# Embedding lookups, pairwise feature dot products and a three-layer MLP

A Trainium2 kernel in raw Bass, and a series of changes to it. Each change is traced through the code, then its result is given.

The kernel runs 2048 samples in four chunks of 512, each split into two windows of two 128-sample tiles. Pool gathers 18 features' rows by indirect DMA and PE transposes them, while 8 features are looked up by one-hot matmuls against tables held in SBUF as a rounded part and a remainder. ACT moves both into `xt`; PE then forms the dot products of every pair of the 27 features in PSUM, DVE packs them through `zs` into `packed`, and PE and ACT carry them through the MLP to `h1[0:1, 0, :]`, which SP sends out. While the tables load, the seven `raw` views borrow the bytes of `h1`, `zt`, `w1` and `w2`. Each engine has its own stream, and all order between them comes from counted semaphores.

## The inputs

The reference program's inputs, by name, type and shape:

~~~text
r_dense_x: float32 [2048, 128]
ids: int32 [2048, 26]
tbl_0: float32 [12500, 128]
tbl_1: float32 [1250, 128]
tbl_2: float32 [12500, 128]
tbl_3: float32 [125000, 128]
tbl_4: float32 [12500, 128]
tbl_5: float32 [12500, 128]
tbl_6: float32 [1000, 128]
tbl_7: float32 [12500, 128]
tbl_8: float32 [1000, 128]
tbl_9: float32 [1250, 128]
tbl_10: float32 [12500, 128]
tbl_11: float32 [1000, 128]
tbl_12: float32 [1000, 128]
tbl_13: float32 [1000, 128]
tbl_14: float32 [1000, 128]
tbl_15: float32 [1250, 128]
tbl_16: float32 [1250, 128]
tbl_17: float32 [1250, 128]
tbl_18: float32 [1250, 128]
tbl_19: float32 [1250, 128]
tbl_20: float32 [1250, 128]
tbl_21: float32 [1000, 128]
tbl_22: float32 [1000, 128]
tbl_23: float32 [1250, 128]
tbl_24: float32 [1000, 128]
tbl_25: float32 [1000, 128]
W_top1: float32 [479, 512]
b_top1: float32 [512]
W_top2: float32 [512, 256]
b_top2: float32 [256]
W_top3: float32 [256, 1]
~~~

## The kernel

This version passes the check below.

~~~python
from contextlib import ExitStack
import numpy as np
import concourse.bass as bass
from concourse import mybir
from concourse.alu_op_type import AluOpType as ALU
ACT = mybir.ActivationFunctionType
F32 = mybir.dt.float32
F32R = mybir.dt.float32r
I32 = mybir.dt.int32
P = 128
B = 2048
D = 128
F = 26
TILES = B // P
CT = 4
CS = CT * P
CHUNKS = TILES // CT
WT = 2
WINDOWS = CT // WT
Q = 32
QUADS = P // Q
ONE_HOT = [6, 8, 11, 12, 13, 14, 21, 22]
GATHERED = [f for f in range(F) if f not in ONE_HOT]
NO, NG = len(ONE_HOT), len(GATHERED)
ROWS = 1000
KT = 8
RP = ROWS // KT
DENSE = 26
ORDER = GATHERED + [DENSE] + ONE_HOT
NF = F + 1
GROUP = 4
GROUPS = [list(range(g, min(g + GROUP, NG))) for g in range(0, NG, GROUP)]
NGR = len(GROUPS)
GS = NF - 1
PK = (NF - 1) // 2
PAIRS = PK * NF
ZT = [(s, min(P, PAIRS - s)) for s in range(0, PAIRS, P)]
NZ = len(ZT)
H1, H2 = 512, 256
T1, T2 = H1 // P, H2 // P
MLP_USES = T1 + T2 + 1
RING = 8
UNITS = NO * KT
HALF = NO // 2
assert UNITS % RING == 0 and PAIRS == NF * (NF - 1) // 2
W0_USES = [("L", 0), ("L", 1), ("T", 0, 0), ("L", 2), ("T", 0, 1), ("L", 3), ("T", 0, 2), ("L", 4), ("T", 0, 3),
           ("L", 5), ("T", 0, 4), ("L", 6), ("T", 1, 0), ("L", 7), ("T", 1, 1), ("T", 1, 2), ("T", 1, 3), ("T", 1, 4)]
W1_USES = [("T", t, g) for t in range(WT, CT) for g in range(NGR)]
USES = W0_USES + W1_USES
NU = len(USES)
USE = {u: i for i, u in enumerate(USES)}
assert NU == NO + CT * NGR and NU % 2 == 0
def build(nc, t_, out):
    ctx = ExitStack()
    with ctx:
        def sb(name, shape, dt=F32):
            return ctx.enter_context(nc.sbuf_tensor(name, shape, dt))
        def pb(name, shape):
            return ctx.enter_context(nc.psum_tensor(name, shape, F32))
        def sem(name):
            return ctx.enter_context(nc.semaphore(name))
        gather_ids = sb("gather_ids", [P, TILES, NG], I32)
        rows = [sb(f"rows{t}", [P, NG, D]) for t in range(WT)]
        xt = sb("xt", [P, CS, NF])
        dense_x = sb("dense_x", [P, CS])
        ids = sb("ids", [P, NO, CS], I32)
        ids_from = ids[:, :, :].bitcast(F32)
        onehot = sb("onehot", [P, RING, CS], F32R)
        table = sb("table", [P, NO, 2, KT, D], F32R)
        first_i = sb("first_i", [P, 1], I32)
        first = sb("first", [P, 1])
        ident = sb("ident", [P, P])
        lower = sb("lower", [P, PK, PK])
        zs = sb("zs", [P, GS, Q])
        packed = [sb(f"packed{t}", [P, PK, NF]) for t in range(WT)]
        zt = sb("zt", [P, NZ + 1, CS])
        h1 = sb("h1", [P, T1, CS])
        h2 = zt
        w1 = sb("w1", [P, NZ + 1, H1])
        w2 = sb("w2", [P, T1, H2])
        cols = sb("cols", [P, T1 + T2 + T2])
        raw = [b[:, a:a + n, :].rearrange("p a s -> p (a s)").rearrange("p (k d) -> p k d", k=KT)
               for b, a, n in ((h1, 0, 2), (h1, 2, 2), (zt, 0, 2), (zt, 2, 2), (w1, 0, 2), (w1, 2, 2), (w2, 0, T1))]
        RAWS = len(raw)
        ps_tr = [pb(f"ps_tr{i}", [P, 512]) for i in range(2)]
        ps_gram = [pb(f"ps_gram{t}", [P, Q, Q]) for t in range(WT)]
        ps_mlp = pb("ps_mlp", [P, CS])
        ps_zt = pb("ps_zt", [P, CS])
        s_gids = sem("s_gids")
        s_ids = sem("s_ids")
        s_from = sem("s_from")
        s_densex = sem("s_densex")
        s_densez = sem("s_densez")
        s_rows = [[sem(f"s_rows{t}_{g}") for g in range(NGR)] for t in range(WT)]
        s_raw = [sem(f"s_raw{j}") for j in range(NO)]
        s_w = sem("s_w")
        s_cols = sem("s_cols")
        s_out = sem("s_out")
        s_ident = sem("s_ident")
        s_const = sem("s_const")
        s_first = sem("s_first")
        s_high = sem("s_high")
        s_low = sem("s_low")
        s_unit = sem("s_unit")
        s_unit_used = sem("s_unit_used")
        s_tr = sem("s_tr")
        s_evac = sem("s_evac")
        s_xdense = sem("s_xdense")
        s_gram = sem("s_gram")
        s_zero = sem("s_zero")
        s_zs = sem("s_zs")
        s_pack1 = sem("s_pack1")
        s_packed = sem("s_packed")
        s_ztps = sem("s_ztps")
        s_zt = sem("s_zt")
        s_mlp = sem("s_mlp")
        s_act = sem("s_act")
        s_carrier = {e: sem(f"s_carrier_{e}") for e in ("dve", "pool", "sp")}
        def later(c, t=0):
            return t > 0 or not isinstance(c, int) or c > 0
        def bank(what):
            return ps_tr[USE[what] % 2]
        def mlp_bank(n):
            return (ps_mlp, ps_zt)[n % 2]
        block = ctx.enter_context(nc.Block())
        @block.sync
        def _(sp):
            def load_ids(c):
                sp.dma_start(ids[:, :, :].rearrange("p a s -> p (a s)"),
                             t_["ids_onehot"][bass.ds(c, 1), :].to_broadcast([P, NO * CS])).then_inc(s_ids, 16)
            def load_dense_x(c):
                sp.dma_start(dense_x[:, :], t_["dense"][:, bass.ds(c * CS, CS)]).then_inc(s_densex, 16)
            def load_dense_z(c):
                sp.dma_start(zt[:, NZ, :], t_["dense"][:, bass.ds(c * CS, CS)]).then_inc(s_densez, 16)
            def send_y(c):
                sp.wait_ge(s_act, (c + 1) * MLP_USES)
                sp.sem_inc(s_carrier["sp"], 1)
                sp.dma_start(out.rearrange("(a n) o -> a (n o)", a=CHUNKS)[bass.ds(c, 1), :], h1[0:1, 0, :]
                             ).then_inc(s_out, 16)
            sp.dma_start(gather_ids[:, :, :], t_["ids_gather"].rearrange("p (t f) -> p t f", t=TILES)).then_inc(s_gids, 16)
            for j, f in enumerate(ONE_HOT):
                if j >= RAWS:
                    sp.wait_ge(s_low, j - RAWS + 1)
                sp.dma_start(raw[j % RAWS][0:RP, :, :], t_[f"tbl_{f}"].rearrange("(p k) d -> p k d", k=KT)
                             ).then_inc(s_raw[j], 16)
                if j == 0:
                    load_ids(0)
                    sp.dma_start(cols[:, :], t_["cols"]).then_inc(s_cols, 16)
                    load_dense_x(0)
            full = sum(n == P for _, n in ZT)
            sp.wait_ge(s_low, NO)
            sp.dma_start(w1[:, 0:full, :], t_["w1"][0:full * P, :].rearrange("(k p) n -> p k n", p=P)).then_inc(s_w, 16)
            sp.dma_start(w1[0:ZT[-1][1], full, :], t_["w1"][full * P:PAIRS, :]).then_inc(s_w, 16)
            sp.dma_start(w1[:, NZ, :], t_["w1"][PAIRS:PAIRS + D, :]).then_inc(s_w, 16)
            sp.dma_start(w2[:, :, :], t_["W_top2"].rearrange("(k p) n -> p k n", p=P)).then_inc(s_w, 16)
            load_dense_z(0)
            def ahead(c):
                sp.wait_ge(s_unit, (c + 1) * UNITS)
                sp.sem_inc(s_carrier["sp"], 1)
                load_ids(c + 1)
                sp.wait_ge(s_xdense, c + 1)
                sp.sem_inc(s_carrier["sp"], 1)
                load_dense_x(c + 1)
            def behind(c):
                sp.wait_ge(s_mlp, (c - 1) * MLP_USES + T1)
                sp.sem_inc(s_carrier["sp"], 1)
                load_dense_z(c)
                send_y(c - 1)
            ahead(0)
            with sp.Fori(1, CHUNKS - 1) as c:
                ahead(c)
                behind(c)
            behind(CHUNKS - 1)
            send_y(CHUNKS - 1)
            sp.wait_ge(s_out, 16 * CHUNKS)
        @block.gpsimd
        def _(pool):
            def gather(c, w):
                for t in range(w * WT, (w + 1) * WT):
                    for r, f in enumerate(GATHERED):
                        pool.indirect_dma_start(
                            rows[t % WT][:, r, :], None, t_[f"tbl_{f}"],
                            bass.IndirectOffsetOnAxis(ap=gather_ids[:, c * CT + t, r:r + 1], axis=0)
                        ).then_inc(s_rows[t % WT][r // GROUP], 16)
            pool.iota(first_i[:, :], pattern=[[0, 1]], base=0, channel_multiplier=-KT).then_inc(s_const, 1)
            pool.memset(ident[:, :], 0.0).then_inc(s_ident, 1)
            pool.memset(lower[:, :, :], 1.0).then_inc(s_const, 1)
            pool.wait_ge(s_ident, 1)
            pool.affine_select(out=ident[:, :], in_=ident[:, :], compare_op=ALU.not_equal, fill=1.0,
                               base=0, pattern=[[-1, P]], channel_multiplier=1).then_inc(s_ident, 1)
            pool.wait_ge(s_const, 2)
            pool.affine_select(out=lower[:, :, :], in_=lower[:, :, :], compare_op=ALU.is_gt, fill=0.0,
                               base=1, pattern=[[1, PK], [-1, PK]], channel_multiplier=0).then_inc(s_const, 1)
            pool.wait_ge(s_gids, 16)
            for c in range(CHUNKS):
                for w in range(WINDOWS):
                    if c + w > 0:
                        pool.wait_ge(s_tr, (c * WINDOWS + w) * WT * NGR)
                        pool.wait_ge(s_gram, (c * WINDOWS + w) * WT)
                        pool.sem_inc(s_carrier["pool"], 1)
                    gather(c, w)
        @block.vector
        def _(dve):
            def make_units(c, lo, hi):
                for u in range(lo, hi):
                    j, k = divmod(u, KT)
                    if later(c):
                        dve.wait_ge(s_unit_used, (c - 1) * UNITS + (UNITS + u - RING + 1))
                    elif u >= RING:
                        dve.wait_ge(s_unit_used, u - RING + 1)
                    nc.vector.tensor_scalar(onehot[0:RP, u % RING, :], ids_from[0:RP, j, :],
                                            float(k), None, ALU.is_equal).then_inc(s_unit, 1)
            def units_start(c):
                dve.wait_ge(s_from, (c + 1) * 2)
                make_units(c, 0, RING)
            def pack(c, t):
                dve.wait_ge(s_gram, c * CT + (t + 1))
                if later(c, t):
                    dve.wait_ge(s_packed, c * CT + t)
                    dve.sem_inc(s_carrier["dve"], 1)
                nc.vector.transpose(zs[:, :, :], ps_gram[t % WT][:, :, 0:GS].rearrange("p s g -> p g s")).then_inc(s_zs, 1)
                dve.wait_ge(s_zs, c * CT + (t + 1))
                if later(c) or t >= WT:
                    dve.wait_ge(s_ztps, c * CT + (t - WT + 1))
                nc.vector.tensor_copy(packed[t % WT][:, :, :], zs[:, GS - 1:GS - 1 - PK:-1, NF - 1::-1][:, :, 0:NF]
                                      ).then_inc(s_pack1, 1)
                dve.wait_ge(s_pack1, c * CT + (t + 1))
                dve.sem_inc(s_carrier["dve"], 1)
                nc.vector.copy_predicated(packed[t % WT][:, :, 0:PK], lower[:, :, :].bitcast(I32), zs[:, 0:PK, 0:PK]
                                          ).then_inc(s_packed, 1)
            for t in range(WT):
                nc.vector.memset(ps_gram[t][:, :, :], 0.0).then_inc(s_zero, 1)
            dve.wait_ge(s_const, 1)
            nc.vector.tensor_copy(first[:, :], first_i[:, :]).then_inc(s_first, 1)
            for j in range(NO):
                dve.wait_ge(s_high, j + 1)
                nc.vector.tensor_tensor(table[0:RP, j, 1, :, :], raw[j % RAWS][0:RP, :, :],
                                        table[0:RP, j, 0, :, :].bitcast(F32), ALU.subtract).then_inc(s_low, 1)
                if j == 0:
                    dve.wait_ge(s_from, 1)
                if j == HALF:
                    dve.wait_ge(s_from, 2)
                make_units(0, j * KT, (j + 1) * KT)
            dve.wait_ge(s_const, 3)
            def rest(c, more):
                for t in range(WT):
                    pack(c, t)
                if more:
                    units_start(c + 1)
                for t in range(WT, CT):
                    pack(c, t)
            rest(0, True)
            with dve.Fori(1, CHUNKS - 1) as c:
                make_units(c, RING, UNITS)
                rest(c, True)
            make_units(CHUNKS - 1, RING, UNITS)
            rest(CHUNKS - 1, False)
        @block.scalar
        def _(act):
            def high(j):
                act.wait_ge(s_raw[j], 16)
                nc.scalar.copy(table[0:RP, j, 0, :, :], raw[j % RAWS][0:RP, :, :]).then_inc(s_high, 1)
            def shift_ids(c, h):
                if h == 0:
                    act.wait_ge(s_ids, (c + 1) * 16)
                a = ids[0:RP, h * HALF:(h + 1) * HALF, :]
                nc.scalar.activation(a.bitcast(F32), a, ACT.Identity, bias=first[0:RP, :]).then_inc(s_from, 1)
            def evac_table(c, j):
                act.wait_ge(s_unit_used, c * UNITS + (j + 1) * KT)
                nc.scalar.copy(xt[:, :, NG + 1 + j], bank(("L", j))[:, :]).then_inc(s_evac, 1)
            def evac_dense(c):
                act.wait_ge(s_densex, (c + 1) * 16)
                nc.scalar.copy(xt[:, :, NG], dense_x[:, :]).then_inc(s_xdense, 1)
            def evac_group(c, t, g):
                act.wait_ge(s_tr, (c * CT + t) * NGR + (g + 1))
                n, a = len(GROUPS[g]), GROUPS[g][0]
                nc.scalar.copy(xt[:, t * P:(t + 1) * P, a:a + n].rearrange("p s f -> p f s"),
                               bank(("T", t, g))[:, 0:n * P].rearrange("p (f s) -> p f s", f=n)).then_inc(s_evac, 1)
            def evac_zt(c, t):
                act.wait_ge(s_ztps, c * CT + (t + 1))
                full = sum(n == P for _, n in ZT)
                nc.scalar.copy(zt[:, 0:full, t * P:(t + 1) * P],
                               ps_zt[:, 0:full * P].rearrange("p (k s) -> p k s", k=full))
                nc.scalar.copy(zt[0:ZT[-1][1], full, t * P:(t + 1) * P],
                               ps_zt[0:ZT[-1][1], full * P:(full + 1) * P]).then_inc(s_zt, 1)
            def relu1(c, j):
                act.wait_ge(s_mlp, c * MLP_USES + (j + 1))
                nc.scalar.activation(h1[:, j, :], mlp_bank(j)[:, :], ACT.Relu, bias=cols[:, j:j + 1]).then_inc(s_act, 1)
            def relu2(c, j):
                act.wait_ge(s_mlp, c * MLP_USES + (T1 + j + 1))
                nc.scalar.activation(h2[:, j, :], mlp_bank(T1 + j)[:, :], ACT.Relu, bias=cols[:, T1 + j:T1 + j + 1]
                                     ).then_inc(s_act, 1)
            def keep_y(c):
                act.wait_ge(s_mlp, (c + 1) * MLP_USES)
                nc.scalar.copy(h1[0:1, 0, :], mlp_bank(T1 + T2)[0:1, :]).then_inc(s_act, 1)
            def evac_use(c, u):
                if u[0] == "L":
                    evac_table(c, u[1])
                else:
                    evac_group(c, u[1], u[2])
            def window0(c):
                if later(c):
                    for t in range(WT, CT):
                        evac_zt(c - 1, t)
                    act.wait_ge(s_gram, c * CT)
                evac_dense(c)
                for u in W0_USES:
                    evac_use(c, u)
            def window1(c):
                if later(c):
                    for j in range(T1):
                        relu1(c - 1, j)
                        if j:
                            evac_group(c, WT, j - 1)
                    for j in range(T2):
                        relu2(c - 1, j)
                        evac_group(c, WT, T1 - 1 + j)
                    keep_y(c - 1)
                else:
                    for g in range(NGR):
                        evac_group(c, WT, g)
                for t in range(WT):
                    evac_zt(c, t)
                if later(c):
                    act.wait_ge(s_out, c * 16)
                for g in range(NGR):
                    evac_group(c, WT + 1, g)
            def next_ids(c):
                for h in range(2):
                    shift_ids(c + 1, h)
            high(0)
            act.wait_ge(s_first, 1)
            shift_ids(0, 0)
            high(1)
            high(2)
            shift_ids(0, 1)
            for j in range(3, NO):
                high(j)
            act.wait_ge(s_cols, 16)
            window0(0)
            next_ids(0)
            window1(0)
            with act.Fori(1, CHUNKS - 1) as c:
                window0(c)
                next_ids(c)
                window1(c)
            window0(CHUNKS - 1)
            window1(CHUNKS - 1)
            for t in range(WT, CT):
                evac_zt(CHUNKS - 1, t)
            for j in range(T1):
                relu1(CHUNKS - 1, j)
            for j in range(T2):
                relu2(CHUNKS - 1, j)
            keep_y(CHUNKS - 1)
        @block.tensor
        def _(pe):
            def bank_free(c, u):
                if later(c):
                    pe.wait_ge(s_evac, c * NU + (u - 1))
                elif u >= 2:
                    pe.wait_ge(s_evac, u - 1)
            def lookup(c, j):
                bank_free(c, USE["L", j])
                for k in range(KT):
                    pe.wait_ge(s_unit, c * UNITS + (j * KT + k + 1))
                    if not later(c) and k == 0:
                        pe.wait_ge(s_low, j + 1)
                    for part in range(2):
                        i = nc.tensor.matmul(bank(("L", j))[:, :], table[0:RP, j, part, k, :],
                                             onehot[0:RP, (j * KT + k) % RING, :],
                                             start=(k == 0 and part == 0), stop=(k == KT - 1 and part == 1))
                    i.then_inc(s_unit_used, 1)
            def turn(c, t, g):
                bank_free(c, USE["T", t, g])
                pe.wait_ge(s_rows[t % WT][g], (c * WINDOWS + (t // WT + 1)) * (16 * len(GROUPS[g])))
                for k, r in enumerate(GROUPS[g]):
                    i = nc.tensor.transpose(bank(("T", t, g))[:, k * P:(k + 1) * P], rows[t % WT][:, r, :], ident[:, :])
                i.then_inc(s_tr, 1)
            def gram(c, t):
                pe.wait_ge(s_evac, c * NU + (USE["T", t, NGR - 1] + 1))
                if t == 0:
                    pe.wait_ge(s_xdense, c + 1)
                if later(c) or t >= WT:
                    pe.wait_ge(s_zs, c * CT + (t - WT + 1))
                else:
                    pe.wait_ge(s_zero, WT)
                for s in range(Q):
                    for q in range(QUADS):
                        x = t * P + q * Q + s
                        i = nc.tensor.matmul(ps_gram[t % WT][q * Q:q * Q + GS, s, 0:GS], xt[:, x, 0:GS],
                                             xt[:, x, 1:NF], start=True, stop=True)
                i.then_inc(s_gram, 1)
            def turn_pairs(c, t):
                pe.wait_ge(s_packed, c * CT + (t + 1))
                if later(c, t):
                    pe.wait_ge(s_zt, c * CT + t)
                if t == 0 and later(c):
                    pe.wait_ge(s_act, c * MLP_USES)
                flat = packed[t % WT][:, :, :].rearrange("p k i -> p (k i)")
                for k, (a, n) in enumerate(ZT):
                    i = nc.tensor.transpose(ps_zt[0:n, k * P:(k + 1) * P], flat[:, a:a + n], ident[:, :])
                i.then_inc(s_ztps, 1)
            def mlp_bank_free(c, n):
                if n >= 2:
                    pe.wait_ge(s_act, c * MLP_USES + (n - 1))
            def layer1(c, j):
                if j == 0:
                    pe.wait_ge(s_zt, (c + 1) * CT)
                    pe.wait_ge(s_densez, (c + 1) * 16)
                mlp_bank_free(c, j)
                for k in range(NZ + 1):
                    n = ZT[k][1] if k < NZ else D
                    i = nc.tensor.matmul(mlp_bank(j)[:, :], w1[0:n, k, j * P:(j + 1) * P], zt[0:n, k, :],
                                         start=(k == 0), stop=(k == NZ))
                i.then_inc(s_mlp, 1)
            def layer2(c, j):
                pe.wait_ge(s_act, c * MLP_USES + T1)
                mlp_bank_free(c, T1 + j)
                for k in range(T1):
                    i = nc.tensor.matmul(mlp_bank(T1 + j)[:, :], w2[:, k, j * P:(j + 1) * P], h1[:, k, :],
                                         start=(k == 0), stop=(k == T1 - 1))
                i.then_inc(s_mlp, 1)
            def layer3(c):
                pe.wait_ge(s_act, c * MLP_USES + (T1 + T2))
                for k in range(T2):
                    i = nc.tensor.matmul(mlp_bank(T1 + T2)[0:1, :], cols[:, T1 + T2 + k:T1 + T2 + k + 1], h2[:, k, :],
                                         start=(k == 0), stop=(k == T2 - 1))
                i.then_inc(s_mlp, 1)
            def window0(c, before):
                if before is not None:
                    for t in range(WT, CT):
                        turn_pairs(before, t)
                for u in W0_USES:
                    if u[0] == "L":
                        lookup(c, u[1])
                    else:
                        turn(c, u[1], u[2])
                for t in range(WT):
                    gram(c, t)
            def window1(c, before):
                if before is not None:
                    for j in range(T1):
                        layer1(before, j)
                        if j:
                            turn(c, WT, j - 1)
                    for j in range(T2):
                        layer2(before, j)
                        turn(c, WT, T1 - 1 + j)
                    layer3(before)
                else:
                    for g in range(NGR):
                        turn(c, WT, g)
                for t in range(WT):
                    turn_pairs(c, t)
                for g in range(NGR):
                    turn(c, WT + 1, g)
                for t in range(WT, CT):
                    gram(c, t)
            pe.wait_ge(s_ident, 2)
            pe.wait_ge(s_cols, 16)
            window0(0, None)
            window1(0, None)
            pe.wait_ge(s_w, 16 * 4)
            with pe.Fori(1, CHUNKS) as c:
                window0(c, c - 1)
                window1(c, c - 1)
            for t in range(WT, CT):
                turn_pairs(CHUNKS - 1, t)
            for j in range(T1):
                layer1(CHUNKS - 1, j)
            for j in range(T2):
                layer2(CHUNKS - 1, j)
            layer3(CHUNKS - 1)
def pair_row(a, b):
    f, g = min(a, b), max(a, b)
    return f * NF - f * (f + 1) // 2 + (g - f - 1)
def kernel(**inputs):
    import concourse.bacc as bacc
    from concourse.bass_utils import run_bass_kernel_spmd
    nc = bacc.Bacc("TRN2", target_bir_lowering=False, num_devices=1)
    x = {name: np.ascontiguousarray(a) for name, a in inputs.items()}
    slots = [(i, k) if i < k else (NF - 1 - i, NF - k) for k in range(1, PK + 1) for i in range(NF)]
    perm = [pair_row(ORDER[f], ORDER[g]) for f, g in slots] + list(range(PAIRS, PAIRS + D))
    arrays = {name: x[name] for name in ["W_top2"] + [f"tbl_{f}" for f in range(F)]}
    arrays["w1"] = x["W_top1"][perm]
    arrays["dense"] = np.ascontiguousarray(x["r_dense_x"].T)
    arrays["cols"] = np.ascontiguousarray(np.concatenate(
        [x["b_top1"].reshape(T1, P), x["b_top2"].reshape(T2, P), x["W_top3"].reshape(T2, P)]).T)
    arrays["ids_gather"] = np.ascontiguousarray(
        x["ids"].reshape(TILES, P, F)[:, :, GATHERED].transpose(1, 0, 2)).reshape(P, TILES * NG)
    arrays["ids_onehot"] = np.ascontiguousarray(
        x["ids"].reshape(CHUNKS, CS, F)[:, :, ONE_HOT].transpose(0, 2, 1)).reshape(CHUNKS, NO * CS)
    t_ = {n: nc.dram_tensor(f"in_{n}", a.shape, mybir.dt.from_np(a.dtype), kind="ExternalInput").ap()
          for n, a in arrays.items()}
    out = nc.dram_tensor("out_y", (B, 1), F32, kind="ExternalOutput").ap()
    build(nc, t_, out)
    r = run_bass_kernel_spmd(nc, [{f"in_{n}": a for n, a in arrays.items()}], core_ids=[0])
    return r.results[0]["out_y"]
~~~

## The check

Each version is built for the chip and then run in the instruction-level simulator with its race detector on. The run must end, and the outputs must be finite and agree with the reference within bounds. A version can fail by a data race (a PSUM bank conflict among them), a semaphore race, a deadlock, NaN or inf, wrong values, a read of memory that it has not written, or a refusal by the build. The simulator fills memory that was never written with NaN and refuses most reads of bytes that still belong to an earlier tile.

## Change 1, to the kernel above

~~~diff
--- before.py
+++ after.py
@@ -40,6 +40,8 @@
 T1, T2 = H1 // P, H2 // P
 MLP_USES = T1 + T2 + 1
 RING = 8
+PAUSE = 128
+FILLS = 8
 UNITS = NO * KT
 HALF = NO // 2
 assert UNITS % RING == 0 and PAIRS == NF * (NF - 1) // 2
@@ -79,6 +81,7 @@
         w1 = sb("w1", [P, NZ + 1, H1])
         w2 = sb("w2", [P, T1, H2])
         cols = sb("cols", [P, T1 + T2 + T2])
+        pause = sb("pause", [P, PAUSE])
         raw = [b[:, a:a + n, :].rearrange("p a s -> p (a s)").rearrange("p (k d) -> p k d", k=KT)
                for b, a, n in ((h1, 0, 2), (h1, 2, 2), (zt, 0, 2), (zt, 2, 2), (w1, 0, 2), (w1, 2, 2), (w2, 0, T1))]
         RAWS = len(raw)
@@ -108,6 +111,7 @@
         s_xdense = sem("s_xdense")
         s_gram = sem("s_gram")
         s_zero = sem("s_zero")
+        s_pause = sem("s_pause")
         s_zs = sem("s_zs")
         s_pack1 = sem("s_pack1")
         s_packed = sem("s_packed")
@@ -175,6 +179,9 @@
             sp.wait_ge(s_out, 16 * CHUNKS)
         @block.gpsimd
         def _(pool):
+            def rest_pool(n):
+                for _ in range(n):
+                    pool.memset(pause[:, :], 0.0).then_inc(s_pause, 1)
             def gather(c, w):
                 for t in range(w * WT, (w + 1) * WT):
                     for r, f in enumerate(GATHERED):
@@ -182,6 +189,7 @@
                             rows[t % WT][:, r, :], None, t_[f"tbl_{f}"],
                             bass.IndirectOffsetOnAxis(ap=gather_ids[:, c * CT + t, r:r + 1], axis=0)
                         ).then_inc(s_rows[t % WT][r // GROUP], 16)
+                        rest_pool(FILLS)
             pool.iota(first_i[:, :], pattern=[[0, 1]], base=0, channel_multiplier=-KT).then_inc(s_const, 1)
             pool.memset(ident[:, :], 0.0).then_inc(s_ident, 1)
             pool.memset(lower[:, :, :], 1.0).then_inc(s_const, 1)
~~~

The change adds a `pause` buffer and a semaphore `s_pause`, and has Pool issue eight memsets of `pause` after every indirect gather, each incrementing `s_pause`. Two things are to be checked: whether successive memsets in `rest_pool`, which write the same bytes of `pause`, are ordered as the race detector requires, and whether SBUF has room for `pause` beside the existing buffers.

`rest_pool(n)` emits `pool.memset(pause[:, :], 0.0).then_inc(s_pause, 1)` eight times in a row, each covering all 128 partitions and all 128 columns. `s_pause` is raised each time, but no line waits on it; the last waits in Pool's stream before the first call are on `s_const` and `s_gids`. The Trainium skill, page "GPSIMD Engine Reference", states that consecutive Pool instructions are not a barrier and that completion gates what waits on the instruction's semaphore, not the next Pool instruction. The second memset of the first call therefore writes `pause` with nothing ordering it after the first, and the two writes race.

On a chip this pair would do no harm: each core serves its own 16 partitions of one instruction and then of the next, both store 0.0, and no line reads `pause`. Only the detector's rule is broken.

The existing buffers take 211,268 bytes of a partition, with `table` (65,536) and `xt` (55,296) the largest. `pause` adds 512, which makes 211,780 of the about 212,800 usable, so room is not what fails.

Verdict: it fails with a data race.

Result: the version failed with a data race.

~~~text
RaceCondition: Single-core race (core 0)
WRITE(pause) without proper synchronization with prior op WRITE(pause) which is Pool instruction #12, but this WRITE is only synchronized with Pool instructions through #8.
Prior Instruction I-149 :  PL Memset out=[dt.float32@pause_set:[[128, 128], [1, 128]]] mode=Const constant=0  update:S[s_pause]++1
Current Instruction I-150 :  PL Memset out=[dt.float32@pause_set:[[128, 128], [1, 128]]] mode=Const constant=0  update:S[s_pause]++1
~~~

## Change 2, to the kernel above

~~~diff
--- before.py
+++ after.py
@@ -40,6 +40,8 @@
 T1, T2 = H1 // P, H2 // P
 MLP_USES = T1 + T2 + 1
 RING = 8
+PAUSE = 256
+FILLS = 3
 UNITS = NO * KT
 HALF = NO // 2
 assert UNITS % RING == 0 and PAIRS == NF * (NF - 1) // 2
@@ -79,6 +81,7 @@
         w1 = sb("w1", [P, NZ + 1, H1])
         w2 = sb("w2", [P, T1, H2])
         cols = sb("cols", [P, T1 + T2 + T2])
+        pause = sb("pause", [P, PAUSE])
         raw = [b[:, a:a + n, :].rearrange("p a s -> p (a s)").rearrange("p (k d) -> p k d", k=KT)
                for b, a, n in ((h1, 0, 2), (h1, 2, 2), (zt, 0, 2), (zt, 2, 2), (w1, 0, 2), (w1, 2, 2), (w2, 0, T1))]
         RAWS = len(raw)
@@ -108,6 +111,7 @@
         s_xdense = sem("s_xdense")
         s_gram = sem("s_gram")
         s_zero = sem("s_zero")
+        s_pause = sem("s_pause")
         s_zs = sem("s_zs")
         s_pack1 = sem("s_pack1")
         s_packed = sem("s_packed")
@@ -175,6 +179,13 @@
             sp.wait_ge(s_out, 16 * CHUNKS)
         @block.gpsimd
         def _(pool):
+            fills = [0]
+            def rest_pool(n):
+                for _ in range(n):
+                    if fills[0]:
+                        pool.wait_ge(s_pause, fills[0])
+                    pool.memset(pause[:, :], 0.0).then_inc(s_pause, 1)
+                    fills[0] += 1
             def gather(c, w):
                 for t in range(w * WT, (w + 1) * WT):
                     for r, f in enumerate(GATHERED):
@@ -182,6 +193,7 @@
                             rows[t % WT][:, r, :], None, t_[f"tbl_{f}"],
                             bass.IndirectOffsetOnAxis(ap=gather_ids[:, c * CT + t, r:r + 1], axis=0)
                         ).then_inc(s_rows[t % WT][r // GROUP], 16)
+                        rest_pool(FILLS)
             pool.iota(first_i[:, :], pattern=[[0, 1]], base=0, channel_multiplier=-KT).then_inc(s_const, 1)
             pool.memset(ident[:, :], 0.0).then_inc(s_ident, 1)
             pool.memset(lower[:, :, :], 1.0).then_inc(s_const, 1)
@@ -199,6 +211,7 @@
                         pool.wait_ge(s_gram, (c * WINDOWS + w) * WT)
                         pool.sem_inc(s_carrier["pool"], 1)
                     gather(c, w)
+            pool.wait_ge(s_pause, fills[0])
         @block.vector
         def _(dve):
             def make_units(c, lo, hi):
~~~

The change has Pool issue three memsets of a new `pause` buffer after every indirect gather, with waits on `s_pause` before each memset but the first and one at the end. Two things are to be checked: whether each wait value from `fills[0]` equals the increments issued before it, and whether SBUF has room for `pause` beside the existing buffers.

`fills = [0]` is created once in Pool's function, and `gather` is called from Python loops, so every `rest_pool` call is unrolled and shares that one counter. The first memset finds 0 and skips the wait; it raises `s_pause` to 1 and the counter becomes 1. Memset number n waits for n - 1, which is exactly the number of increments issued ahead of it, all of them by Pool. There are 4 chunks × 2 windows × 2 tiles × 18 features = 288 gathers, so 864 memsets, and the closing wait asks for 864. Every write of `pause` follows the completed write before it, and no wait asks for an increment that stands behind it in the stream.

Per partition the existing buffers sum to 211,268 bytes. A trn2 partition has 224 KiB, of which 16 KiB is descriptor scratch, leaving about 208 KiB, or about 212,800 bytes. `pause` holds 256 floats, 1,024 bytes, for a total of 212,292, so it fits. No other line touches `pause` or `s_pause`, so the other streams keep their waits.

Verdict: it passes the check.

Result: the version passed the check.

## Change 3, to the kernel above

This one passes the check and is taken as given; a later change starts from it.

~~~diff
--- before.py
+++ after.py
@@ -40,6 +40,8 @@
 T1, T2 = H1 // P, H2 // P
 MLP_USES = T1 + T2 + 1
 RING = 8
+PAUSE = 128
+FILLS = 8
 UNITS = NO * KT
 HALF = NO // 2
 assert UNITS % RING == 0 and PAIRS == NF * (NF - 1) // 2
@@ -79,6 +81,7 @@
         w1 = sb("w1", [P, NZ + 1, H1])
         w2 = sb("w2", [P, T1, H2])
         cols = sb("cols", [P, T1 + T2 + T2])
+        pause = sb("pause", [P, PAUSE])
         raw = [b[:, a:a + n, :].rearrange("p a s -> p (a s)").rearrange("p (k d) -> p k d", k=KT)
                for b, a, n in ((h1, 0, 2), (h1, 2, 2), (zt, 0, 2), (zt, 2, 2), (w1, 0, 2), (w1, 2, 2), (w2, 0, T1))]
         RAWS = len(raw)
@@ -108,6 +111,7 @@
         s_xdense = sem("s_xdense")
         s_gram = sem("s_gram")
         s_zero = sem("s_zero")
+        s_pause = sem("s_pause")
         s_zs = sem("s_zs")
         s_pack1 = sem("s_pack1")
         s_packed = sem("s_packed")
@@ -175,6 +179,9 @@
             sp.wait_ge(s_out, 16 * CHUNKS)
         @block.gpsimd
         def _(pool):
+            def rest_pool(n):
+                for _ in range(n):
+                    pool.memset(pause[:, :], 0.0).then_inc(s_pause, 1)
             def gather(c, w):
                 for t in range(w * WT, (w + 1) * WT):
                     for r, f in enumerate(GATHERED):
~~~

## Change 4, on top of change 3

~~~diff
--- before.py
+++ after.py
@@ -40,8 +40,8 @@
 T1, T2 = H1 // P, H2 // P
 MLP_USES = T1 + T2 + 1
 RING = 8
-PAUSE = 128
-FILLS = 8
+PAUSE = 256
+FILLS = 3
 UNITS = NO * KT
 HALF = NO // 2
 assert UNITS % RING == 0 and PAIRS == NF * (NF - 1) // 2
@@ -189,6 +189,7 @@
                             rows[t % WT][:, r, :], None, t_[f"tbl_{f}"],
                             bass.IndirectOffsetOnAxis(ap=gather_ids[:, c * CT + t, r:r + 1], axis=0)
                         ).then_inc(s_rows[t % WT][r // GROUP], 16)
+                        rest_pool(FILLS)
             pool.iota(first_i[:, :], pattern=[[0, 1]], base=0, channel_multiplier=-KT).then_inc(s_const, 1)
             pool.memset(ident[:, :], 0.0).then_inc(s_ident, 1)
             pool.memset(lower[:, :, :], 1.0).then_inc(s_const, 1)
~~~

The change widens `pause` to 256 columns, sets `FILLS` to three, and calls `rest_pool(FILLS)` after every indirect gather. Two things are to be checked: whether SBUF has room for the wider `pause` beside the existing buffers, and whether consecutive memsets in `rest_pool`, all writing `pause`, are ordered as the race detector requires.

`pause` now has 256 fp32 columns, 1,024 bytes of each partition. The other buffers take 211,268 bytes: 65,536 for `table`, 55,296 for `xt`, 18,432 for the two `rows`, 16,384 each for `ids` and `onehot`, and 39,236 for the rest. The sum of 212,292 stays below the about 212,800 usable bytes, so the buffer fits.

Each call `rest_pool(FILLS)` emits three memsets of `pause[:, :]` with `.then_inc(s_pause, 1)`. The loop body holds no wait, and `s_pause` appears in no `wait_ge` of any engine. After the first gather of `gather(0, 0)`, the first memset writes `pause` and the second writes the same bytes directly behind it. Pool's queue order does not make the first complete before the second starts, because completion does not hold back the next Pool instruction. The second WRITE of `pause` is unordered against the first, which is a data race.

A chip would not be harmed, since each core writes its own 16 partitions in turn, both values are 0.0, and nothing reads `pause`.

Verdict: it fails with a data race.

Result: the version failed with a data race.

~~~text
RaceCondition: Single-core race (core 0)
WRITE(pause) without proper synchronization with prior op WRITE(pause) which is Pool instruction #12, but this WRITE is only synchronized with Pool instructions through #8.
Prior Instruction I-149 :  PL Memset out=[dt.float32@pause_set:[[256, 128], [1, 256]]] mode=Const constant=0  update:S[s_pause]++1
Current Instruction I-150 :  PL Memset out=[dt.float32@pause_set:[[256, 128], [1, 256]]] mode=Const constant=0  update:S[s_pause]++1
~~~

## Change 5, on top of change 2

~~~diff
--- before.py
+++ after.py
@@ -40,8 +40,8 @@
 T1, T2 = H1 // P, H2 // P
 MLP_USES = T1 + T2 + 1
 RING = 8
-PAUSE = 256
-FILLS = 3
+PAUSE = 128
+FILLS = 8
 UNITS = NO * KT
 HALF = NO // 2
 assert UNITS % RING == 0 and PAIRS == NF * (NF - 1) // 2
@@ -211,7 +211,6 @@
                         pool.wait_ge(s_gram, (c * WINDOWS + w) * WT)
                         pool.sem_inc(s_carrier["pool"], 1)
                     gather(c, w)
-            pool.wait_ge(s_pause, fills[0])
         @block.vector
         def _(dve):
             def make_units(c, lo, hi):
~~~

The change narrows `pause` to 128 columns, raises `FILLS` to eight, and removes Pool's closing wait on `s_pause`. Two things are to be checked: whether the waits inside `rest_pool` order every pair of successive writes to `pause`, and whether the kernel can end correctly without a wait for the last memset's increment of `s_pause`.

`rest_pool` still begins each pass with `if fills[0]:` and `pool.wait_ge(s_pause, fills[0])`, and the counter lives in the one list `fills` for all calls. With 288 gathers and eight memsets each there are 2,304 memsets. The first has no predecessor; number n waits for n - 1, up to 2,303 for the last. Every earlier memset has raised `s_pause` by one, so each wait is reached exactly when the previous write of `pause` has completed. Successive writes are ordered both within a call and across calls.

The deleted line was the only wait for 2,304. After the last memset no instruction reads or writes `pause`, and no other engine names `s_pause`, so no access lacks an order and no engine is left waiting. That one increment belongs to an instruction that Pool executes itself, not to SDMA engines that run on after the issuing queue has moved ahead. Pool's DMAs are a separate matter: `turn` waits for the full final count of every `s_rows` semaphore. The kernel also ends with `s_carrier` raised and never waited on.

Verdict: it passes the check.

Result: the version passed the check.

## Change 6, to the kernel above

~~~diff
--- before.py
+++ after.py
@@ -321,8 +321,6 @@
                         evac_group(c, WT, g)
                 for t in range(WT):
                     evac_zt(c, t)
-                if later(c):
-                    act.wait_ge(s_out, c * 16)
                 for g in range(NGR):
                     evac_group(c, WT + 1, g)
             def next_ids(c):
@@ -404,6 +402,8 @@
             def mlp_bank_free(c, n):
                 if n >= 2:
                     pe.wait_ge(s_act, c * MLP_USES + (n - 1))
+                elif later(c):
+                    pe.wait_ge(s_act, c * MLP_USES)
             def layer1(c, j):
                 if j == 0:
                     pe.wait_ge(s_zt, (c + 1) * CT)
~~~

The change removes the scalar engine's wait on `s_out` in `window1` and adds a wait on `s_act` in `mlp_bank_free` for the first two bank uses of later chunks. Two things are to be checked: whether `send_y` has finished reading `h1[0:1, 0, :]` before the next chunk's `relu1` writes it, and whether the added `s_act` count is always reached.

`keep_y(c)` writes `h1[0:1, 0, :]`, and `send_y(c)` reads it by DMA and raises `s_out`. The next writer, `relu1(c + 1, 0)`, now waits only for `s_mlp`. For chunk 1 an order survives: ACT first runs `next_ids(2)`, which waits for an ids load issued behind `send_y(0)` on SP's queue. The Trainium skill, page "DMA: Bandwidth & Descriptors", says that a later descriptor's completion on one engine's queue shows an earlier one has finished reading.

For chunk 2 none survives, because `window1(CHUNKS - 1)` follows no `next_ids`. `relu1(2, 0)` waits for `s_mlp` at 15. `layer1(2, 0)` waits for the third dense load, which `behind(2)` issues ahead of `send_y(1)`, and the fourth waits for `s_mlp` at 18. The write of `h1` is unordered against the read that takes `s_out` to 32.

The added count `c * MLP_USES` is always reached, since `turn_pairs(c, 0)`, earlier in PE's stream, already waits for it. It orders ACT's results, though, and not the DMA: `send_y(1)` itself starts only once `s_act` is 14.

Verdict: it fails with a data race.

Result: the version failed with a data race.

~~~text
RaceCondition: Single-core race (core 0)
WRITE(h1) without proper synchronization with prior op READ(h1) that updates s_out to 32, but this WRITE only waited on s_out >= 0. The prior op is SDMA packets on HWDGE queue of SP (qSPDynamicHW) engines 0 (#26 on engine 0).
Prior Instruction I-121 :  SP DMACopy out=[dt.float32@out_y_set:R[SP_tmp_119][[512, 1], [1, 512]], R64[SP_bcreg1_lo:SP_bcreg1_hi]] in=[dt.float32@h1_set:[[2048, 1], [1, 512]], R64[SP_bcreg1_lo:SP_bcreg1_hi]] queue=qSPDynamicHW mode=Copy oob_is_err=True cce_op=AluOpType.bypass single_packet=False ant_dge_precooked=True  update:S[s_out]+=16
[cut]
~~~

## Change 7, to the kernel above

~~~diff
--- before.py
+++ after.py
@@ -408,6 +408,8 @@
                 if j == 0:
                     pe.wait_ge(s_zt, (c + 1) * CT)
                     pe.wait_ge(s_densez, (c + 1) * 16)
+                    if not later(c):
+                        pe.wait_ge(s_w, 16 * 4)
                 mlp_bank_free(c, j)
                 for k in range(NZ + 1):
                     n = ZT[k][1] if k < NZ else D
@@ -461,7 +463,6 @@
             pe.wait_ge(s_cols, 16)
             window0(0, None)
             window1(0, None)
-            pe.wait_ge(s_w, 16 * 4)
             with pe.Fori(1, CHUNKS) as c:
                 window0(c, c - 1)
                 window1(c, c - 1)
~~~

The change moves the tensor engine's wait on `s_w` from before its `Fori` loop into `layer1`, under the condition `not later(c)`. Two things are to be checked: whether that condition emits the wait for the first `layer1` call, given the chunk value passed to it, and whether the load of `w2` is complete before `layer2` first reads it.

`later(c)` returns `t > 0 or not isinstance(c, int) or c > 0`. `window1(0, None)` never calls `layer1`. Inside the `Fori` the call is `layer1(before, j)` with `before` equal to `c - 1`, a loop expression and not an `int`, so `later` is true even when it stands for chunk 0. The calls after the loop pass `CHUNKS - 1`, which is 3. No call makes `not later(c)` true, so the wait on `s_w` is never emitted.

The data of `w2` is nevertheless in place. SP issues `load_dense_z(0)` after the four weight loads; its 128 partitions use all 16 SDMA engines, and each engine's semaphore increment lands only after that engine's earlier writes. `layer1` waits for `s_densez` at 16 before `layer2` runs, so a chip would read loaded weights.

The semaphore itself breaks the check. Four loads raise `s_w` to 64, and the deleted line was its only wait. The program ends with no engine having waited for those DMA increments, which the detector counts as a semaphore race.

Verdict: it fails with a semaphore race.

Result: the version failed with a semaphore race.

~~~text
SemaphoreRace: The program ends on core 0 but no engine of the core is ordered after these semaphore increments. Wait for each on core 0 before the program ends (a plain Pool drain also waits for Pool's own DMAs):
  semaphore $123 s_w: SP (I-67) (incremented it to 32), SP (I-68) (incremented it to 48), SP (I-69) (incremented it to 64)
~~~

## Change 8, to the kernel above

~~~diff
--- before.py
+++ after.py
@@ -148,7 +148,6 @@
                     sp.dma_start(cols[:, :], t_["cols"]).then_inc(s_cols, 16)
                     load_dense_x(0)
             full = sum(n == P for _, n in ZT)
-            sp.wait_ge(s_low, NO)
             sp.dma_start(w1[:, 0:full, :], t_["w1"][0:full * P, :].rearrange("(k p) n -> p k n", p=P)).then_inc(s_w, 16)
             sp.dma_start(w1[0:ZT[-1][1], full, :], t_["w1"][full * P:PAIRS, :]).then_inc(s_w, 16)
             sp.dma_start(w1[:, NZ, :], t_["w1"][PAIRS:PAIRS + D, :]).then_inc(s_w, 16)
~~~

The change removes the sync engine's wait for `s_low` to reach `NO` before it loads `w1`, `w2` and the dense rows of `zt`. Two things are to be checked: whether the loads of `w1` and `w2` follow the last accesses to the `raw` views sharing their bytes, and whether `load_dense_z(0)` follows the last reads of the `raw` view over `zt[:, NZ, :]`.

`raw[4]` is `w1[:, 0:2, :]`, `raw[5]` is `w1[:, 2:4, :]` and `raw[6]` is `w2`. For j from 1 to 6, SP's table load j fills view j, `high(j)` reads it on ACT, and the DVE subtraction that raises `s_low` to j + 1 reads it last. With the line gone, SP's latest wait on `s_low` is `sp.wait_ge(s_low, j - RAWS + 1)` at j = 7, for count 1, which speaks of view 0 alone.

`full` is 2, so the first weight load writes `w1[:, 0:full, :]`, all of `raw[4]`. SP never waits on `s_raw[4]`, so nothing shows that table load 4 has finished writing. Its 125 rows go over 5 SDMA engines and the 128 rows of the weight load over 16, so being on one queue orders nothing between these bytes. The two writes of `w1` race. `high(4)` is unprotected as well, and a chip could copy weights into `table`.

`load_dense_z(0)` writes `zt[:, 3, :]`, half of `raw[3]`, with the same lack of order. It is issued behind four weight loads, so the clash on `w1` is met first.

Verdict: it fails with a data race.

Result: the version failed with a data race.

~~~text
RaceCondition: Single-core race (core 0)
WRITE(w1) without proper synchronization with prior op WRITE(w1) that updates s_raw4 to 16, but this WRITE only waited on s_raw4 >= 0. Both are SDMA packets (numbered per (queue, engine) ring, over the whole run, in the order their producers registered them): prior is packets on HWDGE queue of SP (qSPDynamicHW) engines 0,1,2,3,4 (#8 on engine 0); current is packets on HWDGE queue of SP (qSPDynamicHW) engines 0,1,2,3,4,5,6,7,8,9,10,11,12,13,14,15 (#12 on engine 0): the two DMAs spray these bytes over their engines differently (or the simulator does not know which engine moves which byte of one  [cut]
[cut]
~~~
